# A change to a kernel

A Trainium2 kernel in raw Bass. Each change is traced through the code before it is run; then its result is given, and at the end why.

## The inputs

From the reference program:

~~~python
kernel_name = 'mk_decoder_preln_d1_seqx_r4_96f840'
~~~

The reference program's inputs, by name, type and shape:

~~~text
x: float32 [4, 512, 512]
itok_BxS_13_99985: int32 [4, 512]
ctx_2048: float32 [4, 512, 512]
L0_attn_Wr: float32 [512, 512]
L0_attn_br: float32 [512]
L0_attn_Wk: float32 [512, 512]
L0_attn_bk: float32 [512]
L0_attn_Wv: float32 [512, 512]
L0_attn_bv: float32 [512]
L0_attn_Wg: float32 [512, 512]
L0_attn_bg: float32 [512]
L0_attn_Wo: float32 [512, 512]
L0_attn_bo: float32 [512]
L0_attn_ln_g: float32 [512]
L0_attn_ln_b: float32 [512]
L0_attn_maa_k: float32 [512]
L0_attn_maa_v: float32 [512]
L0_attn_maa_r: float32 [512]
L0_attn_maa_g: float32 [512]
L0_attn_time_decay: float32 [32]
L0_attn_time_faaaa: float32 [32]
L0_ffn_w_fc: float32 [2048, 512]
L0_ffn_w_proj: float32 [512, 2048]
~~~

## The kernel

This version passes the check below. Parts that the changes do not touch are left out, as marked.

~~~python
import math
from contextlib import ExitStack
import numpy as np
import concourse.bass as bass
from concourse import mybir
F32 = mybir.dt.float32
F32R = mybir.dt.float32r
I32 = mybir.dt.int32
I8 = mybir.dt.int8
U32 = mybir.dt.uint32
ALU = mybir.AluOpType
ACT = mybir.ActivationFunctionType
X = mybir.AxisListType.X
ds = bass.ds
P = 128
B, T, C = 4, 512, 512
H, N = 32, 16
Q = 64
NCH = T // Q
G = C // P
TT = T // P
# ... lines 22 to 34 left out
QW = 1024
ROW_AT = 640
ROW_EX = HID - 2 * ROW_AT
RAW_BYTES = 16 * 512 * 4
# ... lines 39 to 42 left out
def bc(ap, *shape):
    return ap.to_broadcast([P, *shape])
def allocate(nc, ctx):
    k = Shared()
    def sb(name, shape, dt=F32):
        return ctx.enter_context(nc.sbuf_tensor(name, [P, *shape], dt))
# ... lines 49 to 58 left out
    k.W = [ctx.enter_context(nc.psum_tensor(f"work{i}", [P, 512], F32)) for i in range(4)]
    k.A = [ctx.enter_context(nc.psum_tensor(f"scores{i}", [P, 512], F32)) for i in range(4)]
    def dram(name, shape, dt=F32):
        return nc.dram_tensor(name, shape, dt).ap()
    k.rkvg = dram("rkvg", [4, B, G, P, T])
    k.x1 = dram("x1", [B * T, C])
# ... lines 65 to 69 left out
def allocate_time_mix(nc, ctx, k):
    def sb(name, shape, dt=F32):
        return ctx.enter_context(nc.sbuf_tensor(name, [P, *shape], dt))
    k.wb = sb("wb", [G, Q])
    k.wkv = sb("wkv", [H, N])
    k.wm = sb("wm", [H // 2, Q])
    k.scan_w = sb("scan_w", [G, 32, NCH - 1])
# ... lines 77 to 79 left out
        self.nc, self.at, self.end = nc, at, at + size
# ... lines 81 to 87 left out
class QuantSignals:
    def __init__(self, nc, ctx):
        def sem(kind):
            return ctx.enter_context(nc.semaphore("q_" + kind))
        self.w_loaded0, self.w_loaded1, self.stored, self.consts = sem("w_loaded0"), sem("w_loaded1"), sem("stored"), sem("consts")
        self.base_step, self.scaled, self.a_ready, self.t_ready = sem("base_step"), sem("scaled"), sem("a_ready"), sem("t_ready")
        self.d_ready, self.sq_ready, self.err_ready = sem("d_ready"), sem("sq_ready"), sem("err_ready")
        self.pick_step, self.y_ready, self.rounded, self.deq_ready = sem("pick_step"), sem("y_ready"), sem("rounded"), sem("deq_ready")
class Quant:
    D, ERR, Y, DEQ, PICK, STORED = 2, 2, 2, 1, 12, 16
    def __init__(self, nc, place, k, signals, name, width, magnitudes=2, y_of=None):
        self.signals(signals)
        self.nc, self.shrink, self.top, self.off = nc, k.shrink, k.top, k.off
        self.blocks = qb = width // BLK
        self.y_of = y_of
        def sb(kind, shape, dt=F32):
# ... lines 104 to 130 left out
    def init(self, pool):
        for s, credit in ((self.y_ready, self.Y), (self.d_ready, self.D), (self.err_ready, self.ERR),
                          (self.deq_ready, self.DEQ), (self.pick_step, self.PICK), (self.stored, self.STORED)):
            pool.sem_inc(s, credit)
# ... lines 135 to 140 left out
    def base_scale(self, dve, n, j, loads):
# ... lines 142 to 146 left out
        v.tensor_scalar(self.base[j][:], self.amax[:], TINY, 1.0 / QMAX, ALU.max, ALU.mult).then_inc(st, 1)
        dve.wait_ge(st, 3 * n + 2)
        v.reciprocal(self.rbase[j][:], self.base[j][:]).then_inc(st, 1)
    def difference(self, dve, n, j, s):
# ... lines 151 to 153 left out
        v.scalar_tensor_tensor(self.d[u][:], self.t[u][:], float(SHRINKS[s]), self.magnitudes(j), ALU.mult, ALU.add).then_inc(self.d_ready, 1)
# ... lines 155 to 163 left out
    def select(self, dve, n, j):
# ... lines 165 to 168 left out
        v.tensor_tensor(self.cand[:], self.err[:], bc(self.least[:].unsqueeze(1), NS, self.blocks), ALU.not_equal).then_inc(st, 1)
        dve.wait_ge(st, 6 * n + 2 + c)
        v.scalar_tensor_tensor(self.cand[:], self.cand[:], 4.0, bc(self.shrink[:].unsqueeze(2), NS, self.blocks), ALU.mult, ALU.add).then_inc(st, 1)
# ... lines 172 to 175 left out
        v.tensor_tensor(self.scale[:], self.pick[:], self.base[j][:], ALU.mult).then_inc(st, 1)
# ... lines 177 to 201 left out
    def to_base(self, pool, n, j):
# ... lines 203 to 205 left out
        self.nc.gpsimd.tensor_tensor(self.magnitudes(j), self.w[j][:], bc(self.rbase[j][:].unsqueeze(2), self.blocks, BLK), ALU.mult).then_inc(self.scaled, 1)
    def to_grid(self, pool, n, j):
# ... lines 208 to 210 left out
        self.nc.gpsimd.tensor_tensor(self.out(n), self.w[j][:], bc(self.rscale[:].unsqueeze(2), self.blocks, BLK), ALU.mult).then_inc(self.y_ready, 1)
    def from_grid(self, pool, n):
        pool.wait_ge(self.rounded, 2 * n + 2)
        self.nc.gpsimd.tensor_tensor(self.out(n), self.out(n), bc(self.scale[:].unsqueeze(2), self.blocks, BLK), ALU.mult).then_inc(self.deq_ready, 1)
# ... lines 215 to 219 left out
    ("evac", 1, 1), ("q_shrink", 0, 5), ("tr",), ("proj", 2), ("xt",), ("q_base", 1), ("q_pick", 0), ("q_grid", 0),
    ("q_mag", 1), ("xx",), ("mix", 4), ("q_round", 0), ("q_shrink", 1, 0), ("evac", 2, 0), ("q_deq", 0), ("proj", 3),
    ("q_shrink", 1, 1), ("evac", 2, 1), ("q_shrink", 1, 2), ("mix", 5), ("evac", 3, 0), ("q_shrink", 1, 3),
    ("evac", 3, 1), ("q_shrink", 1, 4), ("q_base", 2), ("q_shrink", 1, 5), ("q_mag", 2), ("q_pick", 1),
    ("q_grid", 1), ("q_round", 1), ("q_deq", 1),
]
PROJ_LAST = [x for x in PROJ_STEPS if x not in PROJ_NEXT and x not in (("q_round", 1), ("q_deq", 1))]
PROJ_LAST.insert(PROJ_LAST.index(("evac", 0, 1)) + 1, ("wo",))
# ... lines 228 to 234 stand in the diff
        zone = Area(nc, zone_at, 2 * RAW_BYTES)
        projected = Area(nc, tm_at, WT_BYTES)
        rows = Area(nc, tm_at + WT_BYTES, X_BYTES)
        setup = Area(nc, tm_at + WT_BYTES + X_BYTES, SETUP_BYTES)
        keep = Area(nc, tm_at + WT_BYTES + X_BYTES + SETUP_BYTES, KEEP_BYTES)
        sb = setup.place
        weights = [a["Wr"], a["Wk"], a["Wv"], a["Wg"], a["Wo"]]
        wt = [projected.place(f"wt{m}", [G, C]) for m in range(4)]
# ... lines 243 to 245 left out
        for i in (2, 3):
            xm[i] = zone.place(f"xm{i}", [G, T])
        for i in (0, 1):
            w_nat[i] = zone.place(f"w_nat{i}", [G, C])
        for i in (0, 1):
            xm[i] = zone.place(f"xm{i}", [G, T])
# ... lines 252 to 263 left out
        over, tiles = sb("over", [E, NT]), sb("tiles", [E])
# ... lines 265 to 267 left out
        t_row, diff, rev = sb("t_row", [Q]), sb("diff", [Q]), sb("rev", [1])
        k128, tile_no = sb("k128", [NT]), sb("tile_no", [SLOT_TILES])
        dpos, dgt, deq0 = sb("dpos", [Q]), sb("dgt", [Q]), sb("deq0", [Q])
        not_first = sb("not_first", [32, NCH - 1])
        w_q, wkv_h, diag_u = sb("w_q", [G]), sb("wkv_h", [H]), sb("diag_u", [H // 2, Q])
        xt, xT, xx = rows.place("x_in", [TT, C]), rows.place("xT", [G, T + 1]), rows.place("xx", [G, T])
        out = [keep.place(f"proj_out{i}", [T]) for i in range(G)]
        stats, mv, std, rstd = (keep.place(n, s) for n, s in (("stats", [TT, 6]), ("mv", [TT, 2]), ("std", [TT]), ("rstd", [TT])))
        pause = keep.place("pause", [1])
        vecs_in, heads_in, routed_in, bo_in = sem("vecs_in"), sem("heads_in"), sem("routed_in"), sem("bo_in")
        w_in = [sem(f"w_in{i}") for i in range(5)]
        zeros_ready, zeroed, const_step, dve_step = sem("zeros_ready"), sem("zeroed"), sem("const_step"), sem("dve_step")
        wt_filled = sem("wt_filled")
        small_mm, lam_exp, tables, lam_ready, eid_ready = sem("small_mm"), sem("lam_exp"), sem("tables"), sem("lam_ready"), sem("eid_ready")
        cols_ready, tot_ready, small_read = sem("cols_ready"), sem("tot_ready"), sem("small_read")
        x_loaded, stat_step, std_ready, rstd_ready, xn_ready = sem("x_loaded"), sem("stat_step"), sem("std_ready"), sem("rstd_ready"), sem("xn_ready")
        xT_filled, xT_ready, xx_ready, xT_zero = sem("xT_filled"), sem("xT_ready"), sem("xx_ready"), sem("xT_zero")
        proj_filled = sem("proj_filled")
# ... lines 286 to 290 left out
        WO = 4 * G
        @block.sync
        def _(sp):
            def load_x(b):
                sp.wait_ge(xT_filled, 4 * b + 4)
                sp.dma_start(xt[:], x_v[ds(b, 1)].rearrange("o p t c -> p (o t) c")).then_inc(x_loaded, 16)
            def load_w(i):
                sp.dma_start(w_nat[i][:], weights[i].rearrange("(g p) i -> p g i", p=P)).then_inc(w_in[i], 16)
            def load_tile(b, j):
                q.load(sp, w_v[ds(2 * b + j, 1)].rearrange("o p x -> p (o x)"), 2 * b + j, j)
            def zero_rows(b):
                sp.dma_start(sorted_v[ds(b, 1)].rearrange("o p t d -> p (o t) d"),
                             zeros[:].unsqueeze(1).to_broadcast([P, SLOT_TILES // B, C])).then_inc(zeroed, 16)
            def store(b, m):
                for oc in range(G):
                    sp.wait_ge(proj_done, 16 * b + 4 * m + oc + 1 + 8)
                    dst = k.rkvg[m, ds(b, 1), oc].rearrange("o p t -> p (o t)")
                    sp.dma_start(dst, out[oc][:]).then_inc(out_stored[oc], 16)
            def batch(b, more):
# ... lines 310 to 317 left out
                q.store(sp, deq_v[ds(2 * b, 1)].rearrange("o p x -> p (o x)"), 2 * b)
                if not more:
                    first_loads(sp)
                store(b, 3)
                if more:
                    load_tile(b + 1, 1)
                    q.store(sp, deq_v[ds(2 * b + 1, 1)].rearrange("o p x -> p (o x)"), 2 * b + 1)
# ... lines 325 to 336 left out
            for i in range(G):
                sp.wait_ge(out_stored[i], 16 * (4 * B + 1))
            sp.wait_ge(bo_in, 16)
            sp.wait_ge(zeroed, 16 * B)
        @block.gpsimd
        def _(pool):
# ... lines 343 to 370 left out
            link(g.iota(t_row[:], pattern=[[1, Q]], base=0, channel_multiplier=0, **io))
            link(g.iota(k128[:], pattern=[[P, NT]], base=0, channel_multiplier=0, **io))
            link(g.iota(tile_no[:], pattern=[[1, SLOT_TILES]], base=0, channel_multiplier=0, **io))
            for par in range(2):
                half = slice(Q * par, Q * par + Q)
                link(g.iota(diff[half, :], pattern=[[1, Q]], base=0, channel_multiplier=-1, **io))
                link(g.iota(rev[half, :], pattern=[[0, 1]], base=Q - 1, channel_multiplier=-1, **io))
            g.memset(xT[:, :, 0:1], 0.0).then_inc(xT_zero, 1)
            q.constants(pool)
            q.init(pool)
# ... lines 381 to 389 stand in the diff
                        q.to_base(pool, 2 * b + arg[0], arg[0] % 2)
                    elif step == "q_grid":
                        q.to_grid(pool, 2 * b + arg[0], arg[0])
                    elif step == "q_deq":
                        q.from_grid(pool, 2 * b + arg[0])
            steps(-1, PROJ_FIRST)
            with pool.Fori(0, B - 1) as b:
                steps(b, PROJ_STEPS)
            steps(B - 1, PROJ_LAST)
        @block.scalar
        def _(act):
            s = nc.scalar
            def weight_copies(lo, hi):
                for u in range(lo, hi):
                    w, ic = divmod(u, G)
                    dst = wo if w == 4 else wt[w]
                    act.wait_ge(wt_filled, u + 1)
                    s.activation(dst[:, ic, :], k.W[u % 4][:], ACT.Copy).then_inc(wt_done, 1)
            def steps(b, script):
                for step, *arg in script:
# ... lines 410 to 416 left out
                    elif step == "xt":
                        for ic in range(G):
                            act.wait_ge(xT_filled, 4 * b + 4 + ic + 1 + 4)
                            act.wait_ge(mixed, 16 * b + 16 + 16)
                            s.activation(xT[:, ic, 1:T + 1], k.A[ic][:], ACT.Copy).then_inc(xT_ready, 1)
                    elif step == "weights":
                        weight_copies(0, WO)
                    elif step == "wo":
                        weight_copies(WO, 5 * G)
                    elif step == "evac":
                        m, half = arg
                        for oc in (2 * half, 2 * half + 1):
                            act.wait_ge(proj_filled, 16 * b + 4 * m + oc + 1 + 16)
                            act.wait_ge(out_stored[oc], 16 * (4 * b + m + 1))
                            s.activation(out[oc][:], (k.W, k.A)[m % 2][oc][:], ACT.Silu if m == 3 else ACT.Identity,
                                         bias=k.bv_c[:, oc:oc + 1] if m == 2 else k.cols[:, m, oc:oc + 1]).then_inc(proj_done, 1)
# ... lines 433 to 436 left out
            act.sem_inc(proj_filled, 16)
            act.sem_inc(proj_done, 8)
# ... lines 439 to 446 left out
            s.activation(w_q[:], lam_ch[:], ACT.Exp, scale=float(Q)).then_inc(tables, 1)
            s.activation(wkv_h[:], lam_all[:], ACT.Exp, scale=rev[:, 0:1]).then_inc(tables, 1)
            for hp in range(H // 2):
                s.activation(k.wm[:, hp, :], dpos[:], ACT.Exp, scale=lam_pair[:, hp:hp + 1]).then_inc(tables, 1)
# ... lines 451 to 453 left out
        @block.vector
        def _(dve):
# ... lines 456 to 461 left out
            def steps(b, script):
                for step, *arg in script:
# ... lines 464 to 472 left out
                    elif step == "ln":
# ... lines 474 to 484 left out
                        for t in range(TT):
                            v.tensor_scalar(xt[:, t, :], xt[:, t, :], mv[:, t, 0:1], rstd[:, t:t + 1], ALU.subtract, ALU.mult).then_inc(xn_ready, 1)
                    elif step == "xx":
                        dve.wait_ge(xT_ready, 4 * b + 4 + 4)
                        dve.wait_ge(xT_zero, 1)
                        v.tensor_tensor(xx[:], xT[:, :, 0:T], xT[:, :, 1:T + 1], ALU.subtract).then_inc(xx_ready, 1)
                    elif step == "mix":
# ... lines 492 to 495 left out
                        for ic in range(G):
                            v.scalar_tensor_tensor(xm[m % 4][:, ic, :], xx[:, ic, :], k.cols[:, MAA + m % 4, ic:ic + 1],
                                                   xT[:, ic, 1:T + 1], ALU.mult, ALU.add).then_inc(mixed, 1)
            dve.sem_inc(mixed, 16)
# ... lines 500 to 507 left out
            for e in range(E):
                link(v.tensor_scalar(onehot[:, e, :], eid[:], float(e), None, ALU.is_equal))
                link(v.tensor_tensor_scan(prefix[:, e, :], ones16[:], onehot[:, e, :], 0.0, ALU.mult, ALU.add))
# ... lines 511 to 521 left out
            link(v.tensor_scalar(lam_all[:], lam_all[:], BIG_LAM, -1.0, ALU.min, ALU.mult))
            link(v.tensor_scalar(head_of[:], k.j16[:, 0:P:N], float(N), None, ALU.mult))
            link(v.tensor_tensor(lam_of[:], lam_all[:].rearrange("p (g h) -> p g h", h=8), bc(head_of[:].unsqueeze(1), G, 8), ALU.mult))
            link(v.tensor_reduce(lam_ch[:], lam_of[:], X, ALU.add))
            for par in range(2):
                half = slice(Q * par, Q * par + Q)
                link(v.tensor_copy(lam_pair[half, :], lam_all[half, par:H:2]))
                link(v.tensor_copy(u_pair[half, :], u_all[half, par:H:2]))
            v.sem_inc(lam_ready, 1)
# ... lines 531 to 534 left out
            link(v.tensor_scalar(k.par[:, 0:1], k.par[:, 0:1], float(N), None, ALU.mult))
            link(v.tensor_scalar(k.par[:, 1:2], k.par[:, 0:1], -1.0, 1.0, ALU.mult, ALU.add))
            link(v.tensor_tensor(over[:], bc(counts[:, 1, :].unsqueeze(2), E, NT), bc(k128[:].unsqueeze(1), E, NT), ALU.is_gt))
            link(v.tensor_reduce(tiles[:], over[:], X, ALU.add))
            link(v.tensor_tensor_scan(first[:], ones16[:, 0:E], tiles[:], 0.0, ALU.mult, ALU.add))
            link(v.tensor_tensor(first[:], first[:], tiles[:], ALU.subtract))
            link(v.tensor_scalar(off[:], first[:], float(P), -1.0, ALU.mult, ALU.add))
            link(v.tensor_tensor(off[:], off[:], counts[:, 0, :], ALU.add))
            link(v.tensor_tensor(slot_e[:], prefix[:], bc(off[:].unsqueeze(2), E, NT), ALU.add))
            link(v.tensor_tensor(slot_e[:], slot_e[:], onehot[:], ALU.mult))
            link(v.tensor_reduce(slot_f[:], slot_e[:].rearrange("p e t -> p t e"), X, ALU.add))
            link(v.tensor_copy(k.slot[:], slot_f[:]))
            link(v.tensor_tensor(exp_c[:], bc(tile_no[:].unsqueeze(2), SLOT_TILES, E - 1),
                                 bc(first[:, 1:E].unsqueeze(1), SLOT_TILES, E - 1), ALU.is_ge))
            link(v.tensor_reduce(exp_f[:], exp_c[:], X, ALU.add))
            link(v.tensor_copy(k.expert[:], exp_f[:]))
            link(v.tensor_tensor(diag_u[:], bc(deq0[:].unsqueeze(1), H // 2, Q), bc(u_pair[:].unsqueeze(2), H // 2, Q), ALU.mult))
            dve.wait_ge(tables, 6)
            link(v.tensor_copy(k.wkv[:], bc(wkv_h[:].unsqueeze(2), H, N)))
            for g in range(G):
                link(v.tensor_scalar(k.scan_w[:, g], not_first[:], w_q[:, g:g + 1], None, ALU.mult))
            dve.wait_ge(tables, 6 + H // 2)
            link(v.tensor_tensor(k.wm[:], k.wm[:], bc(dgt[:].unsqueeze(1), H // 2, Q), ALU.mult))
            link(v.tensor_tensor(k.wm[:], k.wm[:], diag_u[:], ALU.add))
# ... lines 559 to 561 left out
        @block.tensor
        def _(pe):
            t = nc.tensor
            def weight_transposes(lo, hi):
                for u in range(lo, hi):
# ... lines 567 to 569 left out
                    if u >= 4:
                        pe.wait_ge(wt_done, u - 3)
# ... lines 572 to 578 left out
            def steps(b, script):
                for step, *arg in script:
                    if step == "tr":
                        pe.wait_ge(xn_ready, 4 * b + 4 + 4)
                        for ic in range(G):
                            if not (isinstance(b, int) and b < 0):
                                pe.wait_ge(proj_done, 16 * b + 4 + ic + 1 + 8)
                            for tt in range(TT):
                                m = t.transpose(k.A[ic][:, P * tt:P * tt + P], xt[:, tt, P * ic:P * ic + P], k.ident[:])
                            m.then_inc(xT_filled, 1)
                    elif step == "weights":
                        pe.wait_ge(cols_ready, 1)
                        pe.wait_ge(small_read, 1)
                        weight_transposes(0, WO)
                    elif step == "wo":
                        for i in range(G):
                            pe.wait_ge(proj_done, 16 * b + i + 1 + 8)
                        weight_transposes(WO, 5 * G)
                        pe.wait_ge(wt_done, 5 * G)
                    elif step == "proj":
                        m = arg[0]
                        pe.wait_ge(mixed, 16 * b + 4 * m + 4 + 16)
                        banks = (k.W, k.A)[m % 2]
                        for oc in range(G):
                            pe.wait_ge(proj_done, 16 * b + 4 * m - 8 + oc + 1 + 8)
                            if m == 3 and not (isinstance(b, int) and b == B - 1):
                                pe.wait_ge(xT_ready, 4 * b + 4 + oc + 1)
                            for ic in range(G):
                                o = slice(P * oc, P * oc + P)
                                mm = t.matmul(banks[oc][:], wt[m][:, ic, o], xm[m][:, ic, :], start=(ic == 0), stop=(ic == G - 1))
                            mm.then_inc(proj_filled, 1)
            pe.sem_inc(xT_filled, 4)
# ... lines 611 to 621 left out
            pe.wait_ge(wt_done, WO)
            with pe.Fori(0, B - 1) as b:
                steps(b, PROJ_STEPS)
            steps(B - 1, PROJ_LAST)
def order(text):
    steps = []
    for word in text.split():
        ahead = word.endswith("+")
        name = word.rstrip("+")
        kind = name.rstrip("0123456789_")
# ... lines 632 to 638 stand in the diff
    rw0+ tail+ tobase0+ rw1+ grid1 deq1 rw2+ tobase1+ scat left rw3+ xbias+ grid0+ deq0+
""")
ACT_ORDER = order("""
    uT1 pos0_5 sqr0_3 vn2 mag1 vbd3 uT2 kbd0+ grstd0 sqr0_4 vbd0+ pos1_0 sqr0_5 pos1_1 ysq1 vn3 uT3 grstd1 sqr1_0 pos1_2
    sqr1_1 ysq2 kbd1+ vbd1+ pos1_3 sqr1_2 ysq3 turn0 grstd2 turn1 pos1_4 turn2 grstd3 turn3 mag0+ sqr1_3 turn4 sqr1_4 pos1_5
    vn0+ kbd2+ sqr1_5 pos0_0+ pos0_1+ uT0+ sqr0_0+ vn1+ pos0_2+ sqr0_1+ kbd3+ pos0_3+ vbd2+ pos0_4+ rstd turn5 turn6 turn7
    turn8 turn9 turn10 turn11 turn12 turn13 turn14 turn15 sqr0_2+ ysq0+
""")
DVE_ORDER = order("""
    err1_0 attm3_1 scan3 err1_1 sums1_0 zn1 err1_2 round0 gated1 base0+ sums1_1 kn0+ tail+ sums1_2 attm0_0+ zn2 err1_3 attm0_1+
# ... lines 649 to 658 left out
def time_mix(nc, k, signals, a, wo, raw, raw_at, raw_in, zone_hi, zone_lo, zone_at, tm_at, at_hi, at_lo, fc_in, scattered):
    ctx = ExitStack()
    with ctx:
        late = Area(nc, tm_at, WT_BYTES)
        search = Area(nc, tm_at + WT_BYTES, X_BYTES)
        early = Area(nc, tm_at + WT_BYTES + X_BYTES, SETUP_BYTES)
        small = Area(nc, tm_at + TM_BYTES - 288, 288)
        q_front = Quant(nc, Area(nc, raw_at, RAW_BYTES).place, k, signals, "q", QW)
        q = Quant(nc, search.place, k, signals, "p", ROW_AT)
        sb = early.place
        def two(name, shape, dt=F32):
            return [sb(f"{name}{i}", shape, dt) for i in range(2)]
        def sem(name):
            return ctx.enter_context(nc.semaphore("at_" + name))
        rkv, gate = two("u_rkv", [3, T]), two("u_gate", [T])
# ... lines 674 to 680 stand in the diff
        kn = [part(zone_lo, 4 + i, 2 * T).rearrange("p (c n) -> p c n", c=NCH) for i in range(2)]
        vn = [part(zone_lo, 6 + i, 2 * T).rearrange("p (c n) -> p c n", c=NCH) for i in range(2)]
        uT, *ssc = (search.place(n, [32, NCH - 1]) for n in ("uT", "ssc0", "ssc1"))
        *yc, sq, grstd_t = (late.place(n, [T]) for n in ("yc0", "yc1", "sq", "grstd_t"))
        yg, xb, h = (late.place(n, [TT, C]) for n in ("yg", "xb", "h_rows"))
        stats, mv, ln_var, rstd = (small.place(n, s) for n, s in (("stats2", [TT, 6]), ("mv2", [TT, 2]), ("ln_var2", [TT]), ("rstd2", [TT])))
# ... lines 687 to 693 stand in the diff
        y_filled, yc_ready, sq_ready, var_filled, gvar_ln, grstd = sem("y_filled"), sem("yc_ready"), sem("sq_ready"), sem("var_filled"), sem("gvar_ln"), sem("grstd")
        zn_ready, gated = sem("zn_ready"), sem("gated")
        wo_filled, x_loaded, xb_ready, x1_ready, x1_stored = sem("wo_filled"), sem("x_loaded"), sem("xb_ready"), sem("x1_ready"), sem("x1_stored")
        stat_step, var_ln, rstd_ready, h_ready, slots_now = sem("stat_step"), sem("var_ln"), sem("rstd_ready"), sem("h_ready"), sem("slots_now")
        turned, at_hi_ready, at_lo_ready = sem("turned"), sem("at_hi_ready"), sem("at_lo_ready")
        rows_left = sem("rows_left")
        x_v = a["x"].rearrange("b (t p) c -> b p t c", p=P)
        x1_v = k.x1.rearrange("(b t p) c -> b p t c", b=B, p=P)
        w_v = a["w_proj"].rearrange("(i p) x -> i p x", p=P)
# ... lines 703 to 706 left out
        proj_done, mixed, wt_done = sem("proj_done"), sem("mixed"), sem("wt_done")
        out_stored = [sem(f"out_stored{i}") for i in range(G)]
        block = ctx.enter_context(nc.Block())
        def last(body):
            return isinstance(body, int) and body == B - 1
# ... lines 712 to 715 left out
        def done(eng, s, n):
            eng.wait_ge(s, n + EARLIER)
        def bank_of(kind, g, x=0):
# ... lines 719 to 721 left out
                if ahead:
                    step(-1, 0, kind, i)
            with eng.Fori(0, B - 1) as b:
                for kind, i, ahead in script:
                    step(b, b + 1 if ahead else b, kind, i)
            for kind, i, ahead in script:
                if not ahead:
                    step(B - 1, B - 1, kind, i)
# ... lines 730 to 739 stand in the diff
            for i in range(G):
# ... lines 741 to 767 stand in the diff
                elif kind == "ld_t":
                    q.load(sp, w_v[ds(b, 1), :, ROW_AT * g:ROW_AT * g + ROW_AT].rearrange("o p x -> p (o x)"), N0 + 2 * b + g, g)
                elif kind == "tail":
                    if isinstance(body, int) and body < 0:
                        q_front.store(sp, fc_rows[LAST_TILE], LAST_TILE)
                elif kind == "st_t":
                    q.store(sp, deq_v[ds(b, 1), :, ROW_AT * g:ROW_AT * g + ROW_AT].rearrange("o p x -> p (o x)"), N0 + 2 * b + g)
                elif kind == "ld_c":
                    sp.wait_ge(q.stored, 16 * N0 + q.STORED)
                    sp.dma_start(raw(4 * b, 4), a["ctx"][ds(b, 1)].rearrange("o (f p) d -> p (o f) d", p=P)).then_inc(raw_in, 16)
                elif kind == "ld_x":
                    done(sp, h_ready, 4 * b)
                    done(sp, x1_stored, 16 * b)
                    sp.sem_inc(passed, 1)
                    sp.dma_start(xb[:], x_v[ds(b, 1)].rearrange("o p t c -> p (o t) c")).then_inc(x_loaded, 16)
                elif kind == "st_x":
                    done(sp, x1_ready, 4 * b + 4)
                    sp.sem_inc(passed, 1)
                    sp.dma_start(x1_v[ds(b, 1)].rearrange("o p t c -> p (o t) c"), xb[:]).then_inc(x1_stored, 16)
            sp.sem_inc(x1_stored, EARLIER)
            sp.wait_ge(mixed, 16 * B + 16)
            sp.wait_ge(proj_done, 16 * B + 8)
# ... lines 790 to 795 left out
        @block.gpsimd
        def _(pool):
            g_ = nc.gpsimd
            def step(body, b, kind, i):
# ... lines 800 to 802 left out
                if kind == "rw":
                    pool.wait_ge(loaded[p], 48 * (2 * b + g // 2 + 1))
                    done(pool, y_filled, U - 1)
                    g_.tensor_tensor(rw[p][:].rearrange("p (c t) -> p c t", t=Q), rkv[p][:, 0, :].rearrange("p (c t) -> p c t", t=Q),
                                     bc(k.wb[:, g:g + 1, :], NCH, Q), ALU.mult).then_inc(rw_ready, 1)
# ... lines 808 to 813 left out
                elif kind == "xbias":
                    pool.wait_ge(x_loaded, 16 * b + 16)
                    g_.tensor_tensor(xb[:], xb[:], k.bo[:].unsqueeze(1).to_broadcast([P, TT, C]), ALU.add).then_inc(xb_ready, 1)
                elif kind == "scat":
                    g_.tensor_copy(slot_now[:], k.slot[:, ds(4 * b, 4)]).then_inc(slots_now, 1)
                    pool.wait_ge(slots_now, 5 * b + 1)
                    for t in range(TT):
# ... lines 821 to 823 left out
                        g_.tensor_tensor(pause_p[:], k.eps[:, 0:1], k.eps[:, 0:1], ALU.mult).then_inc(slots_now, 1)
                        g_.indirect_dma_start(k.h_sorted[:, :], bass.IndirectOffsetOnAxis(slot_now[:, t:t + 1], 0),
                                              h[:, t, :], None).then_inc(scattered, 16)
                elif kind == "tail":
                    if isinstance(body, int) and body < 0:
                        q_front.from_grid(pool, LAST_TILE)
                elif kind == "left" and not last(body):
                    pool.wait_ge(scattered, 64 * b + 64)
                    pool.sem_inc(rows_left, 1)
            pool.sem_inc(rows_left, EARLIER)
            pool.sem_inc(rw_ready, EARLIER)
            program(pool, POOL_ORDER, step)
        @block.scalar
        def _(act):
            s = nc.scalar
            for x in (kbd_ready, vbd_ready, vn_ready, u_ready, yc_ready, sq_ready, gvar_ln, grstd):
                act.sem_inc(x, EARLIER)
            s.preload_act_table_set("natural_log_exp_and_others")
            def step(body, b, kind, i):
# ... lines 843 to 845 left out
                if kind == "turn":
                    if last(body):
# ... lines 848 to 850 left out
                        s.activation(at_place(at_hi, u), four(k.A[u % 4]), ACT.Copy).then_inc(at_hi_ready, 1)
# ... lines 852 to 857 left out
                elif kind == "kbd":
                    act.wait_ge(loaded[p], 48 * (2 * b + g // 2 + 1))
                    done(act, scores_filled, 4 * U - 4)
                    done(act, kn_filled, 2 * U - 2)
                    for par in range(2):
                        s.activation(kbd[p][:, :, par, :], rkv[p][:, 1, :].rearrange("p (c t) -> p c t", t=Q), ACT.Copy,
                                     scale=k.par[:, par:par + 1]).then_inc(kbd_ready, 1)
                elif kind == "vbd":
                    act.wait_ge(loaded[p], 48 * (2 * b + g // 2 + 1))
                    done(act, vn_filled, 2 * U - 2)
                    for par in range(2):
                        s.activation(vbd[p][:, :, par, :], rkv[p][:, 2, :].rearrange("p (c t) -> p c t", t=Q), ACT.Copy,
# ... lines 870 to 876 left out
                elif kind == "uT":
                    done(act, u_filled, U + 1)
                    done(act, scanned, U)
                    s.activation(uT[:].rearrange("p n c -> p c n"),
                                 bank_of("u", g)[:, 0:32 * (NCH - 1)].rearrange("p (c n) -> p c n", n=32), ACT.Copy).then_inc(u_ready, 1)
# ... lines 882 to 893 left out
                elif kind == "rstd" and last(body):
# ... lines 895 to 907 left out
        @block.vector
        def _(dve):
            v = nc.vector
            for x in (kn_ready, attm_ready, scanned, zn_ready, gated, x1_ready, h_ready):
                dve.sem_inc(x, EARLIER)
            def row(b, norms, t):
                dve.wait_ge(rstd_ready, norms)
                done(dve, rows_left, b)
                v.tensor_scalar(h[:, t, :], xb[:, t, :], mv[:, t, 0:1], rstd[:, t:t + 1], ALU.subtract, ALU.mult).then_inc(h_ready, 1)
            def step(body, b, kind, i):
# ... lines 918 to 920 left out
                if kind == "turn":
                    if last(body):
# ... lines 923 to 925 left out
                        v.tensor_tensor(at_place(at_lo, u), four(k.A[u % 4]), at_place(at_hi, u).bitcast(F32), ALU.subtract).then_inc(at_lo_ready, 1)
                elif kind == "tail":
                    if isinstance(body, int) and body < 0:
                        q_front.round_clip(dve, LAST_TILE)
# ... lines 930 to 939 left out
                elif kind == "kn":
                    done(dve, u_filled, U - 1)
                    for x in range(2):
                        nc_ = 4 - x
                        done(dve, kn_filled, 2 * U + x + 1)
                        v.tensor_tensor(kn[p][:, 4 * x:4 * x + nc_, :],
                                        bank_of("kn", g, x)[:, 0:P * nc_].rearrange("p (c n) -> p c n", n=P),
                                        bc(k.wkv[:, 8 * g:8 * g + 8, :].rearrange("p h n -> p (h n)").unsqueeze(1), nc_, P),
                                        ALU.mult).then_inc(kn_ready, 1)
                elif kind == "attm":
                    done(dve, y_filled, U - 1)
                    for x in (2 * i[1], 2 * i[1] + 1):
                        done(dve, scores_filled, 4 * U + x + 1)
                        v.tensor_tensor(attm[p][:, 2 * x:2 * x + 2].rearrange("p c j t -> p c (j t)"),
                                        k.A[x][:].rearrange("p (c x) -> p c x", c=2),
                                        bc(k.wm[:, 4 * g:4 * g + 4, :].rearrange("p j t -> p (j t)").unsqueeze(1), 2, 4 * Q),
                                        ALU.mult).then_inc(attm_ready, 1)
                elif kind == "scan":
                    done(dve, u_ready, U + 1)
                    done(dve, y_filled, U - 1)
                    v.tensor_tensor_scan(ssc[p][:].rearrange("p n c -> p (n c)"), k.scan_w[:, g].rearrange("p n c -> p (n c)"),
                                         uT[:].rearrange("p n c -> p (n c)"), 0.0, ALU.mult, ALU.add).then_inc(scanned, 1)
                elif kind == "zn":
                    done(dve, yc_ready, U + 1)
                    done(dve, grstd, U + 1)
                    v.scalar_tensor_tensor(yc[p][:], yc[p][:], k.cols[:, LNG, g:g + 1], grstd_t[:], ALU.mult, ALU.mult).then_inc(zn_ready, 1)
                elif kind == "gated":
                    done(dve, zn_ready, U + 1)
                    dve.wait_ge(gate_in[p], 16 * (2 * b + g // 2 + 1))
                    done(dve, wo_filled, 4 * b)
                    v.scalar_tensor_tensor(yg[:, g, :], yc[p][:], k.cols[:, LNB, g:g + 1], gate[p][:], ALU.add, ALU.mult).then_inc(gated, 1)
                elif kind == "res":
# ... lines 972 to 974 left out
                    v.tensor_tensor(xb[:, t, :], bank_of("wo", 0, t)[:], xb[:, t, :], ALU.add).then_inc(x1_ready, 1)
                    done(dve, x1_ready, 4 * b + t + 1)
                    v.bn_stats(stats[:, t, :], xb[:, t, :]).then_inc(stat_step, 1)
                    if last(body):
# ... lines 979 to 984 left out
                elif kind == "moments" and not last(body):
# ... lines 986 to 990 left out
                elif kind == "h" and last(body):
# ... lines 992 to 996 left out
        @block.tensor
        def _(pe):
            t_ = nc.tensor
            for x in (kn_filled, vn_filled, scores_filled, u_filled, y_filled, var_filled, wo_filled):
                pe.sem_inc(x, EARLIER)
            def released(b, kind, g, x):
                V = 4 * b + g
                done(pe, *{"kn": (kn_ready, 2 * V + x + 1), "vn": (vn_ready, 2 * V + x + 1), "u": (u_ready, V + 1),
                           "y": (sq_ready, V + 1), "var": (gvar_ln, V + 1), "wo": (x1_ready, 4 * b + x + 1)}[kind])
            def bank(body, kind, g, x=0):
                at = ring[(kind, g, x)]
                first, last = isinstance(body, int) and body < 0, isinstance(body, int) and body == B - 1
                for before in range(at - 4, -1, -4):
                    was, og, ox, ahead = bank_uses[before]
                    if not (first and not ahead or last and ahead):
                        released(body + ahead, was, og, ox)
                        return k.W[at % 4]
                if not first:
                    for before in range(len(bank_uses) - 4 + at % 4, -1, -4):
                        was, og, ox, ahead = bank_uses[before]
                        released(body - 1 + ahead, was, og, ox)
# ... lines 1018 to 1020 left out
            def step(body, b, kind, i):
                g = i[0] if i else 0
                U, p = 4 * b + g, g % 2
                if kind == "kT":
                    done(pe, kbd_ready, 2 * U + 2)
                    for x in range(2):
                        w = bank(body, "kn", g, x)
                        for c in range(4 * x, min(4 * x + 4, NCH - 1)):
                            m = t_.transpose(w[:, P * (c % 4):P * (c % 4) + P], kbd[p][:, c].rearrange("p a s -> p (a s)"), k.ident[:])
                        m.then_inc(kn_filled, 1)
                elif kind == "vT":
                    done(pe, vbd_ready, 2 * U + 2)
                    for x in range(2):
                        w = bank(body, "vn", g, x)
                        for c in range(4 * x, 4 * x + 4):
                            m = t_.transpose(w[:, P * (c % 4):P * (c % 4) + P], vbd[p][:, c].rearrange("p a s -> p (a s)"), k.ident[:])
# ... lines 1037 to 1048 stand in the diff
                    done(pe, kn_ready, 2 * U + 2)
                    done(pe, vn_ready, 2 * U + 2)
                    for c in range(NCH - 1):
                        for j in range(4):
                            o = slice(32 * j, 32 * j + 32)
                            m = t_.matmul(w[o, 32 * c:32 * c + 32], kn[p][:, c, o], vn[p][:, c, o], start=True, stop=True)
                    m.then_inc(u_filled, 1)
                elif kind == "y":
                    w = bank(body, "y", g)
                    done(pe, rw_ready, U + 1)
                    done(pe, attm_ready, 4 * U + 4)
                    done(pe, vn_ready, 2 * U + 2)
                    done(pe, scanned, U + 1)
                    for c in range(NCH):
                        cols = slice(Q * c, Q * c + Q)
                        if c:
                            for j in range(4):
                                o = slice(32 * j, 32 * j + 32)
                                t_.matmul(w[o, cols], ssc[p][o, :, c - 1], rw[p][o, cols], start=True, stop=False, skip_group_check=True)
                        for j in range(4):
                            o = slice(32 * j, 32 * j + 32)
                            m = t_.matmul(w[o, cols], vn[p][:, c, o], attm[p][:, c, j, :], start=(c == 0), stop=True, skip_group_check=True)
                    m.then_inc(y_filled, 1)
                elif kind == "var":
                    w = bank(body, "var", g)
                    done(pe, sq_ready, U + 1)
                    t_.matmul(w[:], k.j16[:], sq[:], start=True, stop=True).then_inc(var_filled, 1)
                elif kind == "turn":
                    if last(body):
                        u = i[0]
                        pe.wait_ge(raw_in, 16 * E)
                        if u < 4:
                            done(pe, attm_ready, 16 * B)
                        else:
                            pe.wait_ge(at_lo_ready, u - 3)
                        for j in range(4):
                            m = t_.transpose(k.A[u % 4][:, P * j:P * j + P], raw(u, 1)[:, 0, P * j:P * j + P], k.ident[:])
                        m.then_inc(turned, 1)
                elif kind == "wo":
                    t = i[0]
                    done(pe, gated, 4 * b + 4)
                    w = bank(body, "wo", 0, t)
                    tok = slice(P * t, P * t + P)
                    for g in range(G):
                        m = t_.matmul(w[:], yg[:, g, tok], wo[:, g, :], start=(g == 0), stop=(g == G - 1))
                    m.then_inc(wo_filled, 1)
            pe.wait_ge(proj_done, 16 * B + 8)
            program(pe, PE_ORDER, step)
def work_bank_uses():
    uses = []
    for kind, i, ahead in PE_ORDER:
        if kind in ("kT", "vT"):
            uses += [({"kT": "kn", "vT": "vn"}[kind], i[0], x, ahead) for x in range(2)]
        elif kind in ("u", "y", "var"):
            uses.append((kind, i[0], 0, ahead))
        elif kind == "wo":
# ... lines 1105 to 1120 left out
        at = SEARCH_PERIOD * n
        for kind, i, _ in script:
# ... lines 1123 to 1127 left out
def experts(nc, k, at_hi, at_lo, fc_hi, fc_lo, raw, raw_t, w_proj, signals, fc_in, pj_in, scattered):
    ctx = ExitStack()
    with ctx:
        def two(name, shape, dt=F32):
            return [ctx.enter_context(nc.sbuf_tensor(f"{name}{i}", [P, *shape], dt)) for i in range(2)]
        def sem(name):
            return ctx.enter_context(nc.semaphore("ex_" + name))
# ... lines 1135 to 1137 left out
        loaded, stored = [sem(f"loaded{i}") for i in range(2)], [sem(f"stored{i}") for i in range(2)]
        fc_filled, fc_hi_ready, fc_lo_ready = sem("fc_filled"), sem("fc_hi_ready"), sem("fc_lo_ready")
        hT_filled, hT_hi, hT_lo, p_filled, silu_ready, gu_ready = sem("hT_filled"), sem("hT_hi"), sem("hT_lo"), sem("p_filled"), sem("silu_ready"), sem("gu_ready")
        guT_filled, guT_hi, guT_lo, y_filled, y_ready = sem("guT_filled"), sem("guT_hi"), sem("guT_lo"), sem("y_filled"), sem("y_ready")
        hT_bank, p_bank, guT_bank, y_bank, fc_bank = k.W[0:2], k.W[2:4], k.A[0:2], k.A[2], k.A[3]
        def sb(name, shape, dt=F32):
            return ctx.enter_context(nc.sbuf_tensor(name, [P, *shape], dt))
# ... lines 1145 to 1148 left out
        early_banks = [k.A[3], k.A[2], k.A[1], k.A[0], k.W[3], k.W[2]]
# ... lines 1150 to 1152 left out
        tiles = range(USED_TILES)
# ... lines 1154 to 1159 left out
        block = ctx.enter_context(nc.Block())
        @block.sync
# ... lines 1162 to 1190 left out
        @block.gpsimd
# ... lines 1192 to 1199 left out
        @block.tensor
        def _(pe):
# ... lines 1202 to 1206 left out
            def product(done, bank, lh, ll, n):
                e = pe.value_load(k.expert[0:1, n:n + 1], min_val=0, max_val=E - 1)
                for c in range(4):
                    wh = at_hi[:, ds(4 * e + c, 1), :].rearrange("p o f -> p (o f)")
                    wl = at_lo[:, ds(4 * e + c, 1), :].rearrange("p o f -> p (o f)")
# ... lines 1212 to 1253 left out
        @block.scalar
# ... lines 1255 to 1299 left out
        @block.vector
        def _(dve):
# ... lines 1302 to 1325 left out
            for n in tiles:
                dve.wait_ge(silu_ready, n + 1)
                v.tensor_tensor(gu[n % 2][:], p_bank[n % 2][:], gu[n % 2][:], ALU.mult).then_inc(gu_ready, 1)
# ... lines 1329 to 1340 left out
NBLK = B * T // FB
LAG = 2
def ffn(nc, k, out, fc_hi, fc_lo, pj_hi, pj_lo, raw_t, raw_at, pj_in):
    ctx = ExitStack()
    with ctx:
        def sb(name, shape, dt=F32):
            return ctx.enter_context(nc.sbuf_tensor("ff_" + name, [P, *shape], dt))
        def sem(name):
            return ctx.enter_context(nc.semaphore("ff_" + name))
# ... lines 1350 to 1361 left out
        x_in, x_out, y_in = [sem(f"x_in{i}") for i in range(2)], [sem(f"x_out{i}") for i in range(2)], sem("y_in")
        x2_ready, stat_step, std_ready, rstd_ready, h_ready = (sem(n) for n in ("x2_ready", "stat_step", "std_ready", "rstd_ready", "h_ready"))
        hT_filled, hT_hi, hT_lo, fc_filled, relu_ready, r2_ready, r2_hi, r2_lo, pj_step, pj_filled, out_ready = (sem(n) for n in (
            "hT_filled", "hT_hi", "hT_lo", "fc_filled", "relu_ready", "r2_ready", "r2_hi", "r2_lo", "pj_step", "pj_filled", "out_ready"))
        pt_filled, pt_hi, pt_lo = sem("pt_filled"), sem("pt_hi"), sem("pt_lo")
        x_v = k.x1.rearrange("(b t p) c -> b p t c", t=FT, p=P)
        o_v = out.rearrange("b t c -> (b t) c").rearrange("(i p) c -> i p c", p=P)
        fc_bank, tr_bank, out_bank = k.W[0:2], k.W[2:4], k.A
        def hT_bank(n, t):
            return k.A[t] if n == 0 else tr_bank[t % 2]
# ... lines 1372 to 1376 left out
        block = ctx.enter_context(nc.Block())
        @block.sync
# ... lines 1379 to 1390 left out
        @block.gpsimd
# ... lines 1392 to 1399 left out
        @block.scalar
# ... lines 1401 to 1435 left out
        @block.vector
        def _(dve):
# ... lines 1438 to 1451 left out
            def ln_rows(n):
# ... lines 1453 to 1456 left out
                for t in range(FT):
                    v.tensor_scalar(yg[:, t, :], xs[p][:, t, :], mv[:, t, 0:1], rstd[:, t:t + 1], ALU.subtract, ALU.mult).then_inc(h_ready, 1)
# ... lines 1459 to 1481 left out
            for g in range(STEPS):
# ... lines 1483 to 1487 left out
                v.tensor_tensor(r2[g % 2][:], rl[g % 2][:], rl[g % 2][:], ALU.mult).then_inc(r2_ready, 1)
# ... lines 1489 to 1500 left out
        @block.tensor
        def _(pe):
            t_ = nc.tensor
            def transposed(n, t):
# ... lines 1505 to 1507 left out
                for c in range(4):
                    m = t_.transpose(hT_bank(n, t)[:, P * c:P * c + P], yg[:, t, P * c:P * c + P], k.ident[:])
                m.then_inc(hT_filled, 1)
            def proj(g):
# ... lines 1512 to 1514 left out
                for t in range(FT):
# ... lines 1516 to 1519 left out
                    tok = slice(P * t, P * t + P)
                    rhi, rl_ = rh[g % (LAG + 1)][:, tok], rlo[g % (LAG + 1)][:, tok]
                    t_.matmul(out_bank[t][:], rhi, pj_hi[:, hc, :], start=(hc == 0), stop=False)
                    t_.matmul(out_bank[t][:], rhi, pj_lo[:, hc, :], start=False, stop=False)
                    m = t_.matmul(out_bank[t][:], rl_, pj_hi[:, hc, :], start=False, stop=(hc == HC - 1))
                    if hc == HC - 1:
                        m.then_inc(pj_filled, 1)
                        if t == FT - 1:
                            pe.wait_ge(pj_filled, FT * n + FT)
                            pe.sem_inc(pj_step, 1)
# ... lines 1530 to 1563 left out
def decoder_block(nc, a, out):
    with ExitStack() as ctx:
        k = allocate(nc, ctx)
        raw_in = ctx.enter_context(nc.semaphore("raw_in"))
        fc_in, pj_in = ([ctx.enter_context(nc.semaphore(f"{n}{i}")) for i in range(4)] for n in ("fc_in", "pj_in"))
        scattered = ctx.enter_context(nc.semaphore("scattered"))
# ... lines 1570 to 1572 left out
        zone_hi, zone_lo = (zone.enter_context(nc.sbuf_tensor(n, [P, 16 * 512], F32, side="right")) for n in ("zone_hi", "zone_lo"))
        zone_at = nc.sbuf_top
# ... lines 1575 to 1579 left out
        with ExitStack() as part:
            allocate_time_mix(nc, part, k)
            wo = part.enter_context(nc.sbuf_tensor("wo", [P, G, C], F32))
            part.enter_context(nc.sbuf_tensor("time_mix_area", [P, TM_BYTES // 4], F32, side="right"))
# ... lines 1584 to 1607 left out
~~~

## The check

Each version is built for the chip and then run in the instruction-level simulator with its race detector on. The run must end, and the outputs must be finite and agree with the reference within bounds. A version can fail by a data race, a semaphore race, a deadlock, NaN or inf, wrong values, a read of memory that it has not written, or a refusal by the build. The simulator fills memory that was never written with NaN and refuses most reads of bytes that still belong to an earlier tile.

## Change 1, to the kernel above

~~~diff
--- before.py
+++ after.py
@@ -228,7 +228,7 @@
 LAST_TILE = 2 * B - 1
 WT_BYTES, X_BYTES, SETUP_BYTES, KEEP_BYTES = 4 * G * C * 4, 24608, 22016, 10752
 TM_BYTES = WT_BYTES + X_BYTES + SETUP_BYTES + KEEP_BYTES
-def front(nc, ctx, block, k, q, a, wo, zone_at, tm_at, first_loads, proj_done, mixed, out_stored, blocks, blank, wt_done):
+def front(nc, ctx, block, k, q, a, wo, zone_at, tm_at, first_loads, proj_done, mixed, out_stored, wt_done):
     if True:
         def sem(name):
             return ctx.enter_context(nc.semaphore(name))
@@ -381,9 +381,6 @@
             g.memset(zeros[:], 0.0).then_inc(zeros_ready, 1)
             for i in range(G):
                 pool.sem_inc(out_stored[i], 16)
-            pool.wait_ge(wt_done, WO)
-            for x in blocks:
-                g.memset(x[:], 0.0).then_inc(blank, 1)
             def steps(b, script):
                 for step, *arg in script:
                     if step == "q_base":
@@ -632,7 +629,7 @@
         steps.append((kind, [int(x) for x in name[len(kind):].split("_") if x], int(ahead)))
     return steps
 SP_ORDER = order("""
-    ld_rm3 ld_rkv0+ ld_x ld_rkv1+ ld_c ld_rm0+ ld_g2 ld_t0+ tail+ ld_g3 ld_rm1+ ld_rkv2+ st_t0 ld_g0+ ld_g1+ ld_rkv3+ ld_rm2+
+    ld_rkv0+ ld_x ld_rkv1+ ld_c ld_g2 ld_t0+ tail+ ld_g3 ld_rkv2+ st_t0 ld_g0+ ld_g1+ ld_rkv3+
     ld_t1+ st_x st_t1
 """)
 POOL_ORDER = order("""
@@ -674,7 +671,6 @@
         rw = two("rw", [T])
         def part(zone, i, n):
             return zone[:, n * i:n * i + n]
-        rm = [part(zone_hi, i, 4 * T).rearrange("p (j c t) -> p j c t", j=4, c=NCH) for i in range(2)]
         attm = [part(zone_hi, 2 + i, 4 * T).rearrange("p (c j t) -> p c j t", c=NCH, j=4) for i in range(2)]
         kbd = [part(zone_lo, i, 2 * T).rearrange("p (c a t) -> p c a t", c=NCH, a=2) for i in range(2)]
         vbd = [part(zone_lo, 2 + i, 2 * T).rearrange("p (c a t) -> p c a t", c=NCH, a=2) for i in range(2)]
@@ -687,7 +683,7 @@
         slot_now = small.place("slot_now", [TT], U32)
         pause, pause_p = small.place("pause2", [1]), small.place("pause_p", [1])
         loaded, gate_in = [sem(f"loaded{i}") for i in range(2)], [sem(f"gate_in{i}") for i in range(2)]
-        rm_loaded, blank, passed = [sem(f"rm_loaded{i}") for i in range(2)], sem("blank"), sem("passed")
+        passed = sem("passed")
         kbd_ready, vbd_ready, rw_ready, scores_filled, attm_ready = sem("kbd_ready"), sem("vbd_ready"), sem("rw_ready"), sem("scores_filled"), sem("attm_ready")
         kn_filled, kn_ready, vn_filled, vn_ready = sem("kn_filled"), sem("kn_ready"), sem("vn_filled"), sem("vn_ready")
         u_filled, u_ready, scanned = sem("u_filled"), sem("u_ready"), sem("scanned")
@@ -730,10 +726,6 @@
         def load_unit(sp, b, g):
             for m in (1, 2, 0):
                 sp.dma_start(rkv[g % 2][:, m, :], k.rkvg[m, ds(b, 1), g].rearrange("o p t -> p (o t)")).then_inc(loaded[g % 2], 16)
-        def load_blocks(sp, b, g):
-            for j in range(4):
-                sp.dma_start(rm[g % 2][32 * j:32 * j + 32, j].rearrange("p c t -> p (c t)"),
-                             k.rkvg[0, ds(b, 1), g, 32 * j:32 * j + 32].rearrange("o p t -> p (o t)")).then_inc(rm_loaded[g % 2], 16)
         def load_gate(sp, b, g):
             sp.dma_start(gate[g % 2][:], k.rkvg[3, ds(b, 1), g].rearrange("o p t -> p (o t)")).then_inc(gate_in[g % 2], 16)
         def first_loads(sp):
@@ -741,27 +733,24 @@
                 sp.wait_ge(out_stored[i], 16 * (4 + 1))
             load_unit(sp, 0, 0)
             load_unit(sp, 0, 1)
-            sp.wait_ge(blank, 2)
             for g in range(2):
-                load_blocks(sp, 0, g)
                 load_gate(sp, 0, g)
-        front(nc, ctx, block, k, q_front, a, wo, zone_at, tm_at, first_loads, proj_done, mixed, out_stored, rm, blank, wt_done)
+        front(nc, ctx, block, k, q_front, a, wo, zone_at, tm_at, first_loads, proj_done, mixed, out_stored, wt_done)
         @block.sync
         def _(sp):
             def step(body, b, kind, i):
                 g = i[0] if i else 0
                 U, p = 4 * b + g, g % 2
-                if isinstance(body, int) and body < 0 and kind in ("ld_rkv", "ld_rm", "ld_g") and g < 2:
+                if isinstance(body, int) and body < 0 and kind in ("ld_rkv", "ld_g") and g < 2:
                     return
                 if kind == "ld_rkv":
                     done(sp, kbd_ready, 2 * U - 2)
                     done(sp, vbd_ready, 2 * U - 2)
                     sp.sem_inc(passed, 1)
                     done(sp, rw_ready, U - 1)
+                    done(sp, scores_filled, 4 * U - 4)
+                    sp.sem_inc(passed, 1)
                     load_unit(sp, b, g)
-                elif kind == "ld_rm":
-                    done(sp, scores_filled, 4 * U - 4)
-                    load_blocks(sp, b, g)
                 elif kind == "ld_g":
                     done(sp, gated, U - 1)
                     load_gate(sp, b, g)
@@ -1037,12 +1026,13 @@
                         m.then_inc(vn_filled, 1)
                 elif kind == "sc":
                     done(pe, kbd_ready, 2 * U + 2)
-                    pe.wait_ge(rm_loaded[p], 64 * (2 * b + g // 2 + 1))
                     for x in range(4):
                         done(pe, attm_ready, 4 * U - 4 + x + 1)
                         for c in (2 * x, 2 * x + 1):
-                            m = t_.matmul(k.A[x][:, 4 * Q * (c % 2):4 * Q * (c % 2) + 4 * Q], kbd[p][:, c].rearrange("p a s -> p (a s)"),
-                                          rm[p][:, :, c, :], start=True, stop=True)
+                            for j in range(4):
+                                o, to = slice(32 * j, 32 * j + 32), 4 * Q * (c % 2) + Q * j
+                                m = t_.matmul(k.A[x][:, to:to + Q], kbd[p][o, c].rearrange("p a s -> p (a s)"),
+                                              rkv[p][o, 0, Q * c:Q * c + Q], start=True, stop=True)
                         m.then_inc(scores_filled, 1)
                 elif kind == "u":
                     w = bank(body, "u", g)
~~~

### Trace

1. Hunks in order.
- `front(...)` loses `blocks, blank` and keeps `wt_done`.
- The pool loses `pool.wait_ge(wt_done, WO)` and the two memsets of `rm`.
- `SP_ORDER` loses `ld_rm0..3`.
- `rm` (zone_hi, parts 0 and 1), `rm_loaded` and `blank` go; `passed` stays.
- `load_blocks` goes. `first_loads` loses the `blank` wait and the block loads.
- `ld_rkv` gains `done(sp, scores_filled, 4 * U - 4)` and a second `passed` increment.
- `sc` loses the `rm_loaded` wait. One K=128, N=256 matmul becomes four K=32, N=64 matmuls into `k.A[x]`, with `rkv[p][o, 0, ...]` as moving operand.

2. Arithmetic of `sc`. Formerly `rm[p][:, j, c, :]` was zero outside partitions 32j..32j+31, so column block j received only the products of quadrant j. The new matmul j contracts exactly partitions `o = 32j..32j+31` and writes columns `4*Q*(c%2) + Q*j`. For c=1, j=3 that is 256+192=448..511, inside the 512-column bank; for c=0, j=0 it is 0..63. `rkv[p][:, 0, :]` holds r, because `load_unit` fills index m from `k.rkvg[m]` and the old blocks came from `k.rkvg[0]`. The `(j, t)` order is the one `attm` reads. The values are the same.

3. Who writes r before PE reads it? `load_unit` issues three DMAs of 16 onto `loaded[p]`. ACT waits `48 * (2 * b + g // 2 + 1)` before `kbd`, and PE waits `kbd_ready` at `2 * U + 2`. For U=0 that is 48 then 2; for U=6 (b=1, g=2) it is 48*4=192 then 14. The full 192 means all four units of that slot landed, r included. The chain DMA, ACT, PE covers the new read, so the lost `rm_loaded` wait is replaced.

4. Who may overwrite r too early? Unit U reuses the slot of unit U-2. `scores_filled` rises four per unit, so U-2 is finished at 4(U-2)+4 = 4U-4, plus the `EARLIER` credit that PE gives. The new wait has that number: U=2 waits for 4, U=15 for 56. `rw_ready` at U-1 covers the pool's read of the same r, and the `kbd` and `vbd` waits cover k and v. The WAR closes.

5. Can the added wait deadlock? In the prologue, units 0 and 1 come from `first_loads`, and `ld_rkv2+` waits for sc0, which needs only unit 0. `ld_rkv3+` waits for sc1. `kbd3+` on ACT already waits `scores_filled` at 4U-4 for the same unit, so unit 3 could not advance without sc1 before. The new element is that `ld_t1+`, `st_x` and `st_t1` queue behind sc1. Sc1 needs `attm0`, which `DVE_ORDER` places in its first line, and `kbd1+`. `ld_g2` and `ld_g3` precede `ld_rkv2+`. `PE_ORDER` is left out, so positions on PE cannot be fully checked; nothing printed makes a cycle.

6. What went with `blank`? Its wait also stood before `load_gate`. The gate slots lie in the setup area, as do the `rkv` slots, which `load_unit` filled without waiting for `blank`. `first_loads` still waits `out_stored` at 80: the pool's 16 and four stores of 16. Those stores follow `proj_done`, hence ACT's weight copies and the DVE mixes. The pool's 16 is issued after its iotas. The zeros memset is followed on SP through `zeros_ready` in a left-out line. No printed reader of the gate bytes loses its order. No printed `part(zone_hi, ...)` view takes parts 0 and 1 any more; `attm` uses parts 2 and 3.

7. Operands of the new matmul. Stationary `kbd[p][o, c]` is 32 partitions by 128 columns; moving is 32 by 64; both start at 32j, and output starts at partition 0. All are F32. The `ssc` matmul in `y` already takes stationary and moving operands at each `o`, 96 included. Every new matmul is `start=True, stop=True`: clearing bits over the bank leaves data of the other blocks in place, and nothing accumulates. Each group closes before the next opens.

8. Do the four matmuls write one bank concurrently? For j=0 and j=1 at x=0, c=0 the row tiles are 0..31 and 32..63. Both outputs cover all 128 partitions of `k.A[0]`, columns 0..63 and 64..127. All four quadrants of the bank are shared. The Trainium skill's TensorE page says that matmuls in distinct row groups run concurrently, their starts about 4 ns apart. Its PSUM page says that different row tiles may not access the same PSUM bank at once, that software must keep them apart, and that such writes into one bank × quadrant raise a collision at four or more fp32 columns per matmul. Here there are 64.

9. Does any wait separate them? The loop over j has none: `done(pe, attm_ready, ...)` stands once per x, and `then_inc(scores_filled, 1)` is attached only to the last m, j=3 of the second c. Eight matmuls per bank are issued back to back in changing row groups. In-order start and completion on PE does not help, since the collision is of overlapping writes. Disjoint columns do not help either, because the rule goes by bank × quadrant.

10. Does `y` break the same rule already? Its `ssc` matmuls use row tile j with output `w[o, cols]`, so row tile j writes only quadrant j. The next matmuls there use all 128 rows, a different tiling. `u` uses full K. So the passing code never sends two 32-row tiles into one quadrant of one bank, and the new loop is the first that does. The old `sc` with the block-diagonal `rm` used the whole array and had no row tiles.

11. Remaining place: DVE reads `k.A[x]` after `scores_filled` at 4U+x+1, which follows j=3 of c=2x+1. Matmuls complete in program order, so that increment covers all eight; the next unit's writes wait `attm_ready` at 4U-4+x+1, as before. Closed.

12. Weighing. Values, load order and slot reuse hold; deadlock has no printed cycle. The one fault found is step 9: row tiles 0..3 write the same bank and quadrants with nothing between them. It is met at the first `sc`, on every schedule. The remaining doubt is whether the detector treats two TensorE writes from one queue as a bank conflict. The forecast is a data race in the form of a PSUM bank conflict, with a pass as the alternative.

Verdict before the run: it fails with a data race (chance of passing: 40 in 100).

### Result

The version failed with a data race.

~~~text
PsumBankConflict: PSUM bank conflict (core 0): PE WRITE(scores0) and the earlier PE WRITE(scores0) both use PSUM bank 4, partitions 0-31, and nothing orders them: the earlier instruction is PE instruction #413 and engine PE is only synchronized with PE instructions through #405. PSUM collision: two Tensor Engine matmuls from different row tiles (stationary operands at SBUF partitions 0 and 32, tiling mode 32x128) write the same PSUM bank quadrant (partitions 0-127 and 0-127) without ordering. The PE array runs different row tiles of one tiling mode concurrently; on trn2 this is NRT error 1004 (PSUM_COLLISION) at 4 or more fp32 columns per matmul and silently wrong sums at 1-2 columns.
Prior Instruction I-3879 :  PE Matmult wait:S[at_attm_ready]>=61 out=[dt.float32@scores0_set:[[512, 128], [1, 64]]] in=[dt.float32@u_rkv0_91_set:[[1536, 32], [1, 64]], dt.float32@zone_lo_set:[[8192, 32], [1, 128]]] start_tensor_calc=True stop_tensor_calc=True tile_size=(32, 128) tile_position=(0, 0) 
Current Instruction I-3880 :  PE Matmult out=[dt.float32@scores0_set+64:[[512, 128], [1, 64]]] in=[dt.float32@u_rkv0_91_set+49152:[[1536, 32], [1, 64]], dt.float32@zone_lo_set+262144:[[8192, 32], [1, 128]]] start_tensor_calc=True stop_tensor_calc=True tile_size=(32, 128) tile_position=(32, 0) 
~~~

## Trying a fix

Steps 8 and 9 found it: I-3879 (rows 0) and I-3880 (rows 32) write `scores0`, bank 4, unordered. Giving row tile x its own bank `k.A[x]` for all eight chunks separates them; `attm` must read that layout. No other printed place repeats it.

~~~diff
--- before.py
+++ after.py
@@ -940,7 +940,7 @@
                     for x in (2 * i[1], 2 * i[1] + 1):
                         done(dve, scores_filled, 4 * U + x + 1)
-                        v.tensor_tensor(attm[p][:, 2 * x:2 * x + 2].rearrange("p c j t -> p c (j t)"),
-                                        k.A[x][:].rearrange("p (c x) -> p c x", c=2),
-                                        bc(k.wm[:, 4 * g:4 * g + 4, :].rearrange("p j t -> p (j t)").unsqueeze(1), 2, 4 * Q),
+                        v.tensor_tensor(attm[p][:, :, x, :],
+                                        k.A[x][:].rearrange("p (c t) -> p c t", c=NCH),
+                                        bc(k.wm[:, 4 * g + x, :].unsqueeze(1), NCH, Q),
                                         ALU.mult).then_inc(attm_ready, 1)
                 elif kind == "scan":
@@ -1029,9 +1029,8 @@
                     for x in range(4):
                         done(pe, attm_ready, 4 * U - 4 + x + 1)
-                        for c in (2 * x, 2 * x + 1):
-                            for j in range(4):
-                                o, to = slice(32 * j, 32 * j + 32), 4 * Q * (c % 2) + Q * j
-                                m = t_.matmul(k.A[x][:, to:to + Q], kbd[p][o, c].rearrange("p a s -> p (a s)"),
-                                              rkv[p][o, 0, Q * c:Q * c + Q], start=True, stop=True)
+                        o = slice(32 * x, 32 * x + 32)
+                        for c in range(NCH):
+                            m = t_.matmul(k.A[x][:, Q * c:Q * c + Q], kbd[p][o, c].rearrange("p a s -> p (a s)"),
+                                          rkv[p][o, 0, Q * c:Q * c + Q], start=True, stop=True)
                         m.then_inc(scores_filled, 1)
                 elif kind == "u":
~~~

Each scores bank now receives only one row tile, in every unit, so no two tiles meet in a bank. Eight chunks of 64 columns fill exactly 512. Both semaphores still rise four per unit, one per bank, and `y` waits for all four before reading `attm`. The new risks are the strided `attm` output and a fault hidden behind the first, such as an ordering that `blank` supplied; both look small, so a pass is likely. Chance of passing: 86 in 100.

The patched version passed the check.

The pass confirms that one bank per row tile removes the conflict, with both hunks tested together; the patched version was not run on a chip. The patch cures the fault: the small matmuls and the dropped block loads stay. It gives up changing row tiles within a chunk, since all eight chunks of one row tile are now issued before the next tile starts. The printed code shows no other place to mend.

## Why change 1 failed

The deciding rule is on the Trainium skill's PSUM page and in the message: different row tiles of one tiling mode may not write one bank × quadrant together, disjoint columns or not, and software must order them. Before the change, the zero-padded `rm` let each score matmul use the whole array, so there were no row tiles to keep apart. The fault is also one on a chip: both sources give error 1004.

The trace in hindsight. Steps 8 and 9 decided the case, and step 10 rightly separates the `ssc` matmuls of `y`, where row tile j writes only quadrant j. The result settles step 12's doubt, whether two TensorE writes from one queue are flagged: they are. Step 5's list of what newly queues behind a score step is too short: the same wait in `ld_rkv2+` also puts `st_t0`, `ld_g0+` and `ld_g1+` behind sc0, and in the loop the wait in `ld_rkv0+` puts `ld_x` behind the current batch's sc2, and the wait in `ld_rkv1+` puts `ld_c`, `ld_g2`, `ld_t0+` and `ld_g3` behind its sc3. Step 5 could not place `sc` because `PE_ORDER` is left out, and step 6 leaned on left-out lines about zeroing. Both concern other dangers, and the pass of the patched version, which leaves the load order alone, supports them in the simulator.

To carry over. When a full-height matmul is split into row tiles, or small matmuls are placed in different row tiles, check for each pair of row tiles of one tiling mode that they write different PSUM banks or quadrants, or that something orders them; disjoint columns in one bank are not enough.
